# A change to a kernel

A Trainium2 kernel in Tile for eight cores. Each change is traced through the code before it is run; then its result is given, and at the end why.

## The inputs

From the reference program:

~~~python
kernel_name = 'mk_macaron_d1_jaxref_r8_d9d753'
~~~

The reference program's inputs, by name, type and shape, before any split over the cores:

~~~text
L0_attn_x: bfloat16 [32, 256, 128]
L0_attn_Wq: bfloat16 [128, 128]
L0_attn_Wk: bfloat16 [128, 128]
L0_attn_Wv: bfloat16 [128, 128]
L0_attn_Wo: bfloat16 [128, 128]
L0_attn_bo: bfloat16 [128]
L0_ffn_ln1_g: bfloat16 [128]
L0_ffn_ln1_b: bfloat16 [128]
L0_ffn_Wqkv: bfloat16 [128, 384]
L0_ffn_Wproj: bfloat16 [128, 128]
L0_ffn_ln2_g: bfloat16 [128]
L0_ffn_ln2_b: bfloat16 [128]
L0_ffn_Wgate: bfloat16 [128, 8]
L0_ffn_W1: bfloat16 [8, 128, 512]
L0_ffn_b1: bfloat16 [8, 512]
L0_ffn_W2: bfloat16 [8, 512, 128]
L0_ffn_b2: bfloat16 [8, 128]
~~~

## The kernel

This version passes the check below.

~~~python
import math
import ml_dtypes
import numpy as np
import concourse.bass as bass
from concourse import mybir
from concourse.kernels.custom_comms.mesh import tile_mesh_allgather_device
dt = mybir.dt
AF = mybir.ActivationFunctionType
ALU = mybir.AluOpType
AX = mybir.AxisListType
F32, F16, BF16 = dt.float32, dt.float16, dt.bfloat16
GROUP = [list(range(8))]
EPS = 1e-5
CAPACITY = 2048.0
def input_shard_spec():
    return {"L0_attn_x": (("core_a", "core_b", "hbm"), None, None)}
def _f32_consts():
    p = np.arange(128)
    f = (p % 64) // 8 % 4
    inv = (1.0 / 10000.0 ** (np.arange(0, 8, 2, dtype=np.float32) / np.float32(8.0))).astype(np.float32)
    ang = np.arange(256, dtype=np.float32)[None, :] * inv[f][:, None]
    cos, sin = np.cos(ang), np.sin(ang)
    sc = np.float32(1.0 / math.sqrt(8.0))
    expw = np.tile(8.0 - np.arange(8, dtype=np.float32), (128, 1))
    return np.concatenate([cos * sc, sin * sc, cos, sin, expw], axis=1).astype(np.float32)
def _bf16_consts():
    p = np.arange(128)
    ident = np.eye(128)
    tri = (p[:, None] <= p[None, :]).astype(np.float64)
    ones = np.ones((128, 128))
    return np.concatenate([ident, tri, ones], axis=1).astype(ml_dtypes.bfloat16)
BIG = 60000.0
def _f16_consts():
    sel = np.zeros((128, 4, 2, 64))
    for hp in range(2):
        sel[48 + hp, :, hp, :] = 1.0
    r = np.arange(64)
    sel[64:, :, :] = BIG * np.eye(64)[:, None, None, :]
    tq = np.zeros((128, 64))
    tk = np.zeros((128, 64))
    tq[64:] = -BIG * (r[None, :] < r[:, None])
    tk[64:] = -BIG * (r[None, :] > r[:, None])
    return np.concatenate([sel.reshape(128, 512), tq, tk], axis=1).astype(np.float16)
def kernel(tc, ins, outs):
    nc = tc.nc
    V, S, G, T = nc.vector, nc.scalar, nc.gpsimd, nc.tensor
    out = outs[0]
    PS = bass.MemoryType.PSUM
    cf_d = nc.inline_tensor(_f32_consts(), name="cf32")
    cb_d = nc.inline_tensor(_bf16_consts(), name="cbf16")
    rk_d = nc.inline_tensor(
        np.repeat((np.arange(8)[None, :] < np.arange(8)[:, None]).astype(np.float32), 8, axis=1), name="rkmask"
    )
    ch_d = nc.inline_tensor(_f16_consts(), name="cf16")
    with (
        tc.manual_schedule(engines={mybir.EngineType.PE}),
        tc.tile_pool(name="const", bufs=1) as cp,
        tc.tile_pool(name="state", bufs=1) as sp,
        tc.tile_pool(name="work", bufs=2) as wp,
        tc.tile_pool(name="small", bufs=3) as mp,
        tc.tile_pool(name="psm", bufs=2, space=PS) as psm,
        tc.tile_pool(name="pst", bufs=3, space=PS) as pst,
        tc.tile_pool(name="psx", bufs=2, space=PS) as psx,
        tc.tile_pool(name="pso", bufs=1, space=PS) as pso,
    ):
        cb = cp.tile([128, 128 * 3], BF16, name="cb")
        nc.scalar.dma_start(out=cb[:], in_=cb_d[:, :])
        xin = [cp.tile([128, 4, 128], BF16, name=f"xin{j}") for j in range(2)]
        xd = ins["L0_attn_x"][:, :, :].rearrange("b (q p) d -> p (b q) d", p=128)
        nc.sync.dma_start(out=xin[0][:], in_=xd[:, 0:4, :])
        rows = cp.tile([36, 128], BF16, name="rows")
        for i, k in enumerate(["L0_ffn_ln1_g", "L0_ffn_ln1_b", "L0_ffn_ln2_g", "L0_ffn_ln2_b"]):
            nc.sync.dma_start(out=rows[32 + i : 33 + i, :], in_=ins[k][:].rearrange("(o d) -> o d", o=1))
        nc.sync.dma_start(out=rows[0:32, :], in_=ins["L0_ffn_b1"][:, :].rearrange("e (c f) -> (e c) f", f=128))
        wqkv = cp.tile([128, 384], BF16, name="wqkv")
        nc.scalar.dma_start(out=wqkv[:], in_=ins["L0_ffn_Wqkv"][:, :])
        ch = cp.tile([128, 640], F16, name="ch")
        nc.scalar.dma_start(out=ch[:], in_=ch_d[:, :])
        cf = cp.tile([128, 1024 + 8], F32, name="cf")
        nc.scalar.dma_start(out=cf[:], in_=cf_d[:, :])
        nc.sync.dma_start(out=xin[1][:], in_=xd[:, 4:8, :])
        wproj = cp.tile([128, 128], BF16, name="wproj")
        nc.sync.dma_start(out=wproj[:], in_=ins["L0_ffn_Wproj"][:, :])
        wg = cp.tile([128, 8], BF16, name="wg")
        nc.sync.dma_start(out=wg[:], in_=ins["L0_ffn_Wgate"][:, :])
        bo = cp.tile([1, 128], BF16, name="bo")
        wa = cp.tile([128, 4, 128], BF16, name="wa")
        b2 = cp.tile([32, 4, 128], BF16, name="b2")
        rkm = cp.tile([128, 64], F32, name="rkm")
        w1 = cp.tile([128, 8, 512], BF16, name="w1")
        w2 = cp.tile([128, 8, 4, 128], BF16, name="w2")
        def load_rest():
            for e in range(0, 8, 2):
                nc.sync.dma_start(
                    out=w1[:, e : e + 2, :], in_=ins["L0_ffn_W1"][e : e + 2, :, :].rearrange("e d f -> d e f")
                )
                nc.sync.dma_start(
                    out=w2[:, e : e + 2, :, :],
                    in_=ins["L0_ffn_W2"][e : e + 2, :, :].rearrange("e (c f) d -> f e c d", f=128),
                )
                yield
            G.memset(b2[:], 0.0)
            for t in range(4):
                nc.sync.dma_start(out=b2[8 * t : 8 * t + 8, t, :], in_=ins["L0_ffn_b2"][:, :])
            yield
            pid = nc.sync.partition_id()
            nc.sync.dma_start(out=rkm[:], in_=rk_d[bass.ds(pid, 1), :].to_broadcast([128, 64]))
            yield
            for i, k in enumerate(["L0_attn_Wq", "L0_attn_Wk", "L0_attn_Wv", "L0_attn_Wo"]):
                nc.sync.dma_start(out=wa[:, i, :], in_=ins[k][:, :])
            nc.sync.dma_start(out=bo[:], in_=ins["L0_attn_bo"][:].rearrange("(o d) -> o d", o=1))
            yield
            for j in range(2):
                for hp in range(2):
                    G.tensor_copy(
                        perm(wap[:, j, :])[:, hp, :, :],
                        wa[:, j, :].rearrange("p (c h i) -> p h i c", h=2, i=8)[:, hp, :, :],
                    )
        tabs = (cf[:, 0:512], cf[:, 512:1024])
        expw = cf[:, 1024:1032]
        idb = cb[:, 0:128]
        trib = cb[:, 128:256]
        oneb = cb[:, 256:384]
        qd = [cp.tile([128, 2, 8, 256], F16, name=f"qd{j}") for j in range(3)]
        kz = [cp.tile([128, 8, 4, 2, 64], F16, name=f"kz{j}") for j in range(3)]
        kd = [cp.tile([128, 2, 8, 256], F16, name=f"kd{j}") for j in range(3)]
        qz = [cp.tile([128, 8, 4, 2, 64], F16, name=f"qz{j}") for j in range(3)]
        zsel = ch[:, 0:512].rearrange("p (o c) -> p o c", o=1).to_broadcast([128, 8, 512])
        def clear_copy(d):
            G.memset(d[:, 1, :, :].rearrange("p a t -> p (a t)").bitcast(F32), 0.0)
        def set_mask(eng, d, c0):
            m = ch[:, c0 : c0 + 64].rearrange("p (o c) -> p o c", o=1).to_broadcast([128, 32, 64])
            eng(d[:, 0, :, :].rearrange("p a (b t) -> p (a b) t", t=64), m)
        def set_select(eng, d):
            eng(d[:].rearrange("p a b h t -> p (a b h t)").rearrange("p (u c) -> p u c", c=512), zsel)
        nhalf = cp.tile([128, 8], F32, name="nhalf")
        V.memset(nhalf[:], -0.5)
        euler = cp.tile([128, 32], F32, name="euler")
        V.memset(euler[:], math.e)
        for d in (kd[0], kd[1]):
            clear_copy(d)
        id16 = cp.tile([128, 128], F16, name="id16")
        V.tensor_copy(id16[:], idb)
        id32 = cp.tile([128, 128], F32, name="id32")
        V.tensor_copy(id32[:], idb)
        scr = [nc.dram_tensor(f"scr{i}", [2, 2, 3, 8, 8, 256], F16) for i in range(12)]
        mscr = [nc.dram_tensor(f"mscr{i}", [2, 8, 4, 64], F16) for i in range(12)]
        vz = [cp.tile([128, 2, 4, 8, 18], F16, name=f"vz{j}") for j in range(2)]
        prob = [cp.tile([128, 6 * 512], F16, name=f"prob{i}") for i in range(2)]
        cols = cp.tile([128, 36], F32, name="cols")
        b1c = cols[:, 0:32].rearrange("p (e c) -> p e c", e=8)
        g1c, be1c, g2c, be2c = (cols[:, 32 + i : 33 + i] for i in range(4))
        perm = lambda a: a.rearrange("p (h i c) -> p h i c", h=2, i=8)
        wqr = cp.tile([128, 4, 128], BF16, name="wqr")
        wvf = cp.tile([128, 128], BF16, name="wvf")
        wap = cp.tile([128, 2, 128], BF16, name="wap")
        wv5 = wqkv[:].rearrange("p (c h s i) -> p s h i c", h=2, s=3, i=8)
        def prepare():
            set_mask(V.tensor_copy, kd[0], 576)
            yield
            prow = psm.tile([128, 36], BF16, tag="m", name="prow")
            T.transpose(prow[:], rows[:], idb[0:36, 0:36])
            V.tensor_copy(cols[:], prow[:])
            yield
            for j in (1, 0):
                r = perm(wqr[:, 2 * j + 1, :])
                for hp in range(2):
                    V.tensor_copy(perm(wqr[:, 2 * j, :])[:, hp, :, :], wv5[:, j, hp, :, :])
                    V.tensor_scalar(
                        out=r[:, hp, 0:4, :], in0=wv5[:, j, hp, 4:8, :], scalar1=-1.0, scalar2=None, op0=ALU.mult
                    )
                    V.tensor_copy(r[:, hp, 4:8, :], wv5[:, j, hp, 0:4, :])
            yield
            set_select(V.tensor_copy, qz[0])
            yield
            V.tensor_copy(
                wvf[:].rearrange("p (h i) -> p h i", i=8),
                wqkv[:].rearrange("p (h s i) -> p h s i", s=3, i=8)[:, :, 2, :],
            )
            for j in range(2):
                G.memset(vz[j][:].rearrange("p a b c d -> p (a b c d)").bitcast(F32), 0.0)
                for hp in range(2):
                    G.memset(vz[j][64 * hp : 64 * hp + 64, :, :, :, 9 * hp + 8 : 9 * hp + 9], 1.0)
            prepared.add(("m", 0))
            yield
            set_mask(V.tensor_copy, kd[1], 576)
            yield
            set_select(V.tensor_copy, qz[1])
            prepared.add(("m", 1))
            clear_copy(qd[0])
            yield
            set_mask(V.tensor_copy, qd[0], 512)
            yield
            set_select(V.tensor_copy, kz[0])
            prepared.add(("s", 0))
            clear_copy(qd[1])
            yield
            set_mask(V.tensor_copy, qd[1], 512)
            set_select(S.copy, kz[1])
            prepared.add(("s", 1))
            clear_copy(kd[2])
            yield
            set_mask(G.tensor_copy, kd[2], 576)
            set_select(S.copy, qz[2])
            prepared.add(("m", 2))
            yield
            clear_copy(qd[2])
            set_mask(G.tensor_copy, qd[2], 512)
            set_select(S.copy, kz[2])
            prepared.add(("s", 2))
            for t_ in prob:
                G.memset(t_[:, 2048:3072].bitcast(F32), 0.0)
            yield
        prepared = set()
        x = [sp.tile([128, 4, 128], F32, name=f"x{j}") for j in range(2)]
        xn = [sp.tile([128, 4, 128], F32, name=f"xn{j}") for j in range(2)]
        h2 = [sp.tile([128, 512], F16, name=f"h2_{j}") for j in range(2)]
        h2lo = [sp.tile([128, 512], F16, name=f"h2lo_{j}") for j in range(2)]
        saved = sp.tile([128, 8, 4, 128], F16, name="saved")
        clock, pending, beside = [0], [], []
        def later(n, fn):
            pending.append((clock[0] + n, fn))
        def slot():
            clock[0] += 1
            due = [e_ for e_ in pending if e_[0] <= clock[0]]
            for e_ in due:
                pending.remove(e_)
            for e_ in due:
                e_[1]()
            for g_ in list(beside):
                if next(g_, beside) is beside:
                    beside.remove(g_)
        def run(main):
            for _ in main:
                slot()
        def drain():
            while pending or beside:
                slot()
        def chain(*gens):
            for g_ in gens:
                yield from g_
        order = mybir.DependencyInfo(mybir.DependencyClass.NoSync, mybir.DependencyReason.DATA)
        def act(kind, *args, **kw):
            S.activation(*args, **kw)
        def stats(src, double):
            st = mp.tile([128, 2, 6], F32, tag="bst", name="bst")
            mv = mp.tile([128, 2, 2], F32, tag="mv", name="mv")
            for t in range(2):
                V.bn_stats(st[:, t, :], src[:, t, :])
            for t in range(2):
                V.bn_aggr(mv[:, t, :], st[:, t, :])
            ve = mp.tile([128, 2, 2], F32, tag="ve", name="ve")
            V.tensor_scalar(out=ve[:, 0, :], in0=mv[:, :, 1], scalar1=EPS, scalar2=None, op0=ALU.add)
            if double:
                V.tensor_scalar(
                    out=ve[:, 1, :], in0=mv[:, :, 1], scalar1=1.0 + EPS, scalar2=EPS * EPS, op0=ALU.mult, op1=ALU.add
                )
            n = 2 if double else 1
            r = mp.tile([128, 2, 2], F32, tag="r", name="r")
            G.tensor_tensor(
                out=r[:, 0:n, :], in0=ve[:, 0:n, :], in1=nhalf[:, 0 : 2 * n].rearrange("p (a t) -> p a t", t=2), op=ALU.pow
            )
            return mv, r
        def normalize(dst, src, mv, r):
            nm = mp.tile([128, 2], F32, tag="nmr", name="nmr")
            V.scalar_tensor_tensor(out=nm[:], in0=mv[:, :, 0], scalar=-1.0, in1=r, op0=ALU.mult, op1=ALU.mult)
            for t in range(2):
                S.activation(dst[:, t, :], src[:, t, :], AF.Identity, bias=nm[:, t : t + 1], scale=r[:, t : t + 1])
        def turned(src):
            p = psm.tile([128, 256], F32, tag="m", name="ptr")
            for t in range(2):
                T.transpose(p[:, 128 * t : 128 * t + 128], src[:, t, :], id32[:])
            return p
        def affine(p, gcol, bcol):
            d32 = wp.tile([128, 256], F32, tag="d32", name="d32")
            if gcol is not None:
                S.activation(d32[:], p[:], AF.Identity, bias=bcol, scale=gcol)
            else:
                S.copy(d32[:], p[:])
            return d32
        def split(hi, lo, d32):
            V.tensor_copy(hi, d32[:])
            G.tensor_tensor(out=lo, in0=d32[:], in1=hi, op=ALU.subtract)
        LOAD, TURN = 13, 8
        SC = 1.0 / math.sqrt(8.0)
        flat = lambda a: a.rearrange("p (o f) -> p o f", o=1)
        max_done, score_done = {-3, -2, -1}, {-3, -2, -1}
        def wait(n):
            for _ in range(n):
                yield
        def front(A, b, fast=False):
            ly, rope = A["ly"], A["rope"]
            idx = 4 * ly + b
            j, bb = divmod(b, 2)
            while not A["ready"][b]:
                yield
            src = A["src"][j][:, 2 * bb : 2 * bb + 2, :]
            mv, r = stats(src, rope)
            yield from wait(1 if fast else 3)
            xh = wp.tile([128, 2, 128], F32, tag="xh", name="xh")
            normalize(xh, src, mv, r[:, 1 if rope else 0, :])
            if rope:
                for t in range(2):
                    G.tensor_scalar(
                        out=xn[j][:, 2 * bb + t, :], in0=src[:, t, :], scalar1=mv[:, t, 0:1], scalar2=r[:, 0, t : t + 1],
                        op0=ALU.subtract, op1=ALU.mult,
                    )
            yield from wait(1 if fast else 4)
            p = turned(xh)
            yield
            d32 = affine(p, g1c if rope else None, be1c)
            yield
            h16 = wp.tile([128, 256], F16, tag="h16", name="h16")
            hlo = wp.tile([128, 256], F16, tag="hlo", name="hlo")
            split(h16[:], hlo[:], d32)
            hdup = wp.tile([128, 4, 2, 64], F16, tag="hdup", name="hdup")
            G.tensor_copy(hdup[:], h16[:].rearrange("p (b o k) -> p b o k", b=4, o=1).to_broadcast([128, 4, 2, 64]))
            yield from wait(1 if fast else 3)
            hl = wp.tile([128, 2, 3, 256], F16, tag="hl", name="hl")
            sd = scr[idx]
            def store(w):
                (V if fast else G).tensor_copy(hl[:, w, 2 if w else 1, :], hl[:, w, 0, :])
                for hp in range(2):
                    nc.sync.dma_start(
                        out=sd[w, hp, :, :, :, :].rearrange("s i c t -> (i c) s t"), in_=hl[64 * hp : 64 * hp + 64, w, :, :]
                    )
            if rope:
                for w in (1, 0):
                    p = psm.tile([128, 2, 256], F32, tag="m", name="pq")
                    for i in range(2):
                        T.matmul(p[:, i, :], wqr[:, 2 * w + i, :], h16[:], start=i == 0, stop=False)
                    for i in range(2):
                        T.matmul(p[:, i, :], wqr[:, 2 * w + i, :], hlo[:], start=False, stop=i == 1)
                    yield
                    t1 = wp.tile([128, 2, 256], F32, tag="t1", name="t1")
                    t3 = wp.tile([128, 256], F32, tag="t3", name="t3")
                    V.tensor_tensor(out=t1[:], in0=p[:], in1=tabs[w].rearrange("p (a t) -> p a t", a=2), op=ALU.mult)
                    (V if fast else G).tensor_tensor(out=t3[:], in0=t1[:, 0, :], in1=t1[:, 1, :], op=ALU.add)
                    if not fast:
                        yield
                    V.tensor_copy(hl[:, w, 0, :], t3[:])
                    (V if fast else G).tensor_tensor(
                        out=hl[:, w, 1 if w else 2, :], in0=t3[:], in1=hl[:, w, 0, :], op=ALU.subtract
                    )
                    store(w)
            else:
                p = psm.tile([128, 2, 256], F32, tag="m", name="pq")
                for i in range(2):
                    T.matmul(p[:, i, :], wap[:, i, :], h16[:], start=i == 0, stop=False)
                for i in range(2):
                    T.matmul(p[:, i, :], wap[:, i, :], hlo[:], start=False, stop=i == 1)
                yield
                for w in (1, 0):
                    f = 1.0 if w else SC
                    S.mul(hl[:, w, 0, :], p[:, w, :], f)
                    V.scalar_tensor_tensor(
                        out=hl[:, w, 1 if w else 2, :], in0=p[:, w, :], scalar=f, in1=hl[:, w, 0, :],
                        op0=ALU.mult, op1=ALU.subtract,
                    )
                    store(w)
            A["stored"].add(b)
            yield
            pv = psm.tile([128, 4, 128], F32, tag="m", name="pv")
            for kb in range(4):
                T.matmul(
                    pv[:, kb, :], hdup[:, kb, :, :].rearrange("p o k -> p (o k)"), wvf[:] if rope else wa[:, 2, :],
                    start=kb == 0, stop=kb == 3,
                )
            yield
            for hp in range(2):
                ps = slice(64 * hp, 64 * hp + 64)
                S.copy(
                    vz[j][ps, bb, :, :, 9 * hp : 9 * hp + 8],
                    pv[ps, :, :].rearrange("p k (c h i) -> p k c h i", h=2, i=8)[:, :, :, hp, :],
                )
        def load_maxima(A, b):
            idx = 4 * A["ly"] + b
            while b not in A["stored"] or idx - 3 not in max_done or ("m", idx % 3) not in prepared:
                yield
            n, sd = idx % 3, scr[idx]
            for hp in range(2):
                nc.sync.dma_start(
                    out=kd[n][8 * hp : 8 * hp + 8, :, :, :].rearrange("p c a t -> p c (a t)"),
                    in_=flat(sd[1, hp, 0, :, :, :].rearrange("i c t -> i (c t)")).to_broadcast([8, 2, 2048]),
                )
                nc.sync.dma_start(
                    out=qz[n][8 * hp : 8 * hp + 8, :, :, hp, :],
                    in_=sd[0, hp, 0, :, :, :].rearrange("i c (b t) -> i c b t", b=4),
                )
            A["loaded"][b] = clock[0]
        def load_scores(A, b):
            idx = 4 * A["ly"] + b
            while b not in A["loaded"] or idx - 3 not in score_done or ("s", idx % 3) not in prepared:
                yield
            n, sd = idx % 3, scr[idx]
            nc.sync.dma_start(
                out=qd[n][0:48, :, :, :].rearrange("p c a t -> p c (a t)"),
                in_=flat(sd[0, :, :, :, :, :].rearrange("h s i c t -> (h s i) (c t)")).to_broadcast([48, 2, 2048]),
            )
            for hp in range(2):
                nc.sync.dma_start(
                    out=kz[n][24 * hp : 24 * hp + 24, :, :, hp, :],
                    in_=sd[1, hp, :, :, :, :].rearrange("s i c (b t) -> (s i) c b t", b=4),
                )
            A["front"][b] = clock[0]
        def since(A, key, b, n):
            return b in A[key] and clock[0] >= A[key][b] + n
        def maxima(A, b):
            while not since(A, "loaded", b, LOAD) or 4 * A["ly"] + b - 3 not in score_done:
                yield
            for n in range(10):
                max_bank(A, b, n)
                yield
        raws = {}
        def max_bank(A, b, n):
            ly = A["ly"]
            m_ = (4 * ly + b) % 3
            gg, p = divmod(n, 5)
            if n == 0:
                raws[b] = mp.tile([128, 2, 5, 8], F32, tag="raw", name="raw")
            raw = raws[b]
            mx = psx.tile([128, 512], F32, tag="mx", name="mx")
            jobs = [(p, 3, 0), (p, 2, 256), (p, 0, 448)] if p < 4 else [(c, 1, 128 * c) for c in range(4)]
            for x_, (c, i, o) in enumerate(jobs):
                c += 4 * gg
                lw = qz[m_][:, c, i, :, :].rearrange("p h t -> p (h t)")
                if i:
                    T.matmul(
                        mx[:, o : o + 64 * i], lw, kd[m_][:, 1, c, 0 : 64 * i], start=x_ == 0, stop=False
                    )
                t0 = 64 * i
                T.matmul(
                    mx[:, o + 64 * i : o + 64 * i + 64], lw, kd[m_][:, 0, c, t0 : t0 + 64],
                    start=False, stop=x_ == len(jobs) - 1,
                )
            V.tensor_reduce(
                out=raw[:, gg, p, :], in_=mx[:].rearrange("p (s k) -> p s k", k=64), axis=AX.X, op=ALU.max, negate=True
            )
            if n == 9:
                nm = mp.tile([128, 2, 4, 4], F16, tag="nm", name="nm")
                G.tensor_copy(nm[:, :, :, 0], raw[:, :, 0:4, 7])
                V.tensor_reduce(out=nm[:, :, :, 3], in_=raw[:, :, 0:4, 0:4], axis=AX.X, op=ALU.min)
                V.tensor_reduce(out=nm[:, :, :, 2], in_=raw[:, :, 0:4, 4:7], axis=AX.X, op=ALU.min)
                V.tensor_reduce(
                    out=nm[:, :, :, 1], in_=raw[:, :, 4, :].rearrange("p g (c s) -> p g c s", s=2), axis=AX.X, op=ALU.min
                )
                ms = mscr[4 * ly + b]
                def turn():
                    pn = psm.tile([32, 128], F16, tag="m", name="pn")
                    T.transpose(pn[:], nm[:].rearrange("p g c i -> p (g c i)"), id16[:])
                    nmT = mp.tile([32, 128], F16, tag="nmT", name="nmT")
                    S.copy(nmT[:], pn[:])
                    nc.sync.dma_start(
                        out=ms[:, :, :, :].rearrange("h c i q -> (c i) h q"), in_=nmT[:].rearrange("p (h q) -> p h q", h=2)
                    )
                    nc.sync.dma_start(
                        out=qd[m_][48:50, :, :, :].rearrange("p c a t -> p c (a t)"),
                        in_=flat(ms[:, :, :, :].rearrange("h c i q -> h (c i q)")).to_broadcast([2, 2, 2048]),
                    )
                    A["maxed"][b] = clock[0]
                    max_done.add(4 * ly + b)
                later(3, turn)
        def score_bank(A, b, gg, p, pr):
            m_ = (4 * A["ly"] + b) % 3
            st = pst.tile([128, 512], F32, tag="st", name="st")
            if p < 4:
                jobs = [(p, 0, 0, 1, 0), (p, 0, 1, 3, 64), (p, 1, 2, 2, 256), (p, 2, 2, 1, 384), (p, 2, 3, 1, 448)]
            else:
                jobs = [(c, kb, kb, 1, 128 * c + 32 * (kb - 1)) for c in range(4) for kb in (1, 3)]
            for x_, (c, kb, qb, n, o) in enumerate(jobs):
                c += 4 * gg
                t0 = 64 * qb
                T.matmul(
                    st[:, o : o + 64 * n], kz[m_][:, c, kb, :, :].rearrange("p h t -> p (h t)"),
                    qd[m_][:, 0 if kb == qb else 1, c, t0 : t0 + 64 * n], start=x_ == 0, stop=x_ == len(jobs) - 1,
                )
            if p < 4:
                act("exp", pr[:, 512 * p : 512 * p + 512], st[:], AF.Exp)
            else:
                zp = pr[:, 2048:3072].rearrange("p (s z q) -> p s z q", z=2, q=64)
                act("exp", zp[:, :, 1, :], st[:].rearrange("p (s q) -> p s q", q=64), AF.Exp)
        def pv_pair(b, gg, p, pr, po):
            j, bb = divmod(b, 2)
            c = 4 * gg + p
            o, z = 512 * p, 2048 + 256 * p
            first = c == 0
            for qt, kb, o_ in (
                (0, 0, o), (0, 1, z), (1, 0, o + 128), (1, 1, o + 256), (1, 2, o + 384), (1, 3, z + 128),
            ):
                T.matmul(
                    po[:, qt, c, :], pr[:, o_ : o_ + 128], vz[j][:, bb, kb, c, :], start=first, stop=c == 7 and kb == 3,
                )
                first = False
        def weigh(b, po, wo, bias, emit):
            po4 = po[:].rearrange("p a c (h i) -> p a (c h) i", h=2)
            rl = mp.tile([128, 2, 16, 1], F32, tag="rl", name="rl")
            V.reciprocal(rl[:], po4[:, :, :, 8:9])
            on = wp.tile([128, 2, 16, 8], F16, tag="on", name="on")
            V.tensor_tensor(out=on[:], in0=po4[:, :, :, 0:8], in1=rl[:].to_broadcast([128, 2, 16, 8]), op=ALU.mult)
            def turn():
                pt = psm.tile([128, 256], F16, tag="m", name="pt")
                for qb in range(2):
                    T.transpose(pt[:, 128 * qb : 128 * qb + 128], on[:, qb, :, :].rearrange("p h i -> p (h i)"), id16[:])
                oT = wp.tile([128, 256], F16, tag="oT", name="oT")
                S.copy(oT[:], pt[:])
                def out_():
                    py = psm.tile([128, 2, 128], F32, tag="m", name="py")
                    for qb in range(2):
                        T.matmul(py[:, qb, :], oT[:, 128 * qb : 128 * qb + 128], wo, start=qb == 0, stop=qb == 1 and bias is None)
                    if bias is not None:
                        T.matmul(
                            py[:], oneb[0:1, :], bias.rearrange("p (o d) -> p o d", o=1).to_broadcast([1, 2, 128]),
                            start=False, stop=True,
                        )
                    emit(b, py)
                later(3, out_)
            later(4, turn)
        def scores(A, seqs, prev=None):
            po = A.get("po")
            for u in range(2 * seqs[0], 2 * seqs[-1] + 2):
                b, gg = divmod(u, 2)
                while not since(A, "front", b, LOAD) or not since(A, "maxed", b, TURN):
                    yield
                pr = prob[u % 2]
                for p in range(5):
                    score_bank(A, b, gg, p, pr)
                    if gg == 1 and p == 4:
                        score_done.add(4 * A["ly"] + b)
                    weigh_step(A, p)
                    yield
                A["prev"] = (b, gg, pr)
        def scores_end(A):
            for p in range(4):
                weigh_step(A, p)
                yield
        def weigh_step(A, p):
            if A.get("prev") is None or p == 4:
                return
            b, gg, pr = A["prev"]
            if gg == 0 and p == 0:
                A["po"] = pso.tile([128, 2, 8, 18], F32, tag="po", name="po")
            pv_pair(b, gg, p, pr, A["po"])
            if p == 3:
                A["prev"] = None
                if gg == 1:
                    weigh(b, A["po"], A["wo"], A["bias"], A["emit"])
        def tl(tag, dtype=F32):
            return mp.tile([128, 4, 8], dtype, tag=tag, name=tag)
        bc = lambda a: a.rearrange("p (t o) -> p t o", o=1).to_broadcast([128, 4, 8])
        ew = expw.rearrange("p (o e) -> p o e", o=1).to_broadcast([128, 4, 8])
        def onehot(src, mxv, tag):
            w = tl(tag + "w")
            V.tensor_tensor(out=w[:], in0=src, in1=bc(mxv), op=ALU.is_equal)
            V.tensor_tensor(out=w[:], in0=w[:], in1=ew, op=ALU.mult)
            wm = mp.tile([128, 4], F32, tag=tag + "m", name=tag + "m")
            V.tensor_reduce(out=wm[:], in_=w[:], axis=AX.X, op=ALU.max)
            oh = tl(tag + "o")
            V.tensor_tensor(out=oh[:], in0=w[:], in1=bc(wm[:]), op=ALU.is_equal)
            return oh
        def route(j, pg, chosen, done):
            lg = tl("lg")
            V.tensor_copy(lg[:], pg[:])
            mx1 = mp.tile([128, 4], F32, tag="mx1", name="mx1")
            V.tensor_reduce(out=mx1[:], in_=lg[:], axis=AX.X, op=ALU.max)
            ex = tl("ex")
            V.tensor_tensor(out=ex[:], in0=lg[:], in1=bc(mx1[:]), op=ALU.subtract)
            ee = tl("ee")
            if j == 0:
                S.activation(ee[:], ex[:], AF.Exp)
            oh1 = onehot(lg[:], mx1[:], "o1")
            l2 = tl("l2")
            V.scalar_tensor_tensor(out=l2[:], in0=oh1[:], scalar=-3e38, in1=lg[:], op0=ALU.mult, op1=ALU.add)
            mx2 = mp.tile([128, 4], F32, tag="mx2", name="mx2")
            V.tensor_reduce(out=mx2[:], in_=l2[:], axis=AX.X, op=ALU.max)
            oh2 = onehot(l2[:], mx2[:], "o2")
            mkb = mp.tile([128, 4, 8], BF16, tag=f"mkb{j}", name="mkb")
            V.tensor_tensor(out=mkb[:], in0=oh1[:], in1=oh2[:], op=ALU.add)
            chosen(mkb)
            def gates():
                sm = mp.tile([128, 4], F32, tag="sm", name="sm")
                V.tensor_reduce(out=sm[:], in_=ee[:], axis=AX.X, op=ALU.add)
                rs_ = mp.tile([128, 4], F32, tag="rs_", name="rs_")
                V.reciprocal(rs_[:], sm[:])
                ge = mp.tile([128, 4, 8], F32, tag=f"ge{j}", name="ge")
                V.tensor_tensor(out=ge[:], in0=ee[:], in1=bc(rs_[:]), op=ALU.mult)
                V.tensor_tensor(out=ge[:], in0=ge[:], in1=mkb[:], op=ALU.mult)
                done(ge)
            def power():
                G.tensor_tensor(out=ee[:], in0=euler[:].rearrange("p (t e) -> p t e", t=4), in1=ex[:], op=ALU.pow)
                later(11, gates)
            later(*((3, power) if j else (1, gates)))
        def ffn(ly, finish, ready, src):
            A = {
                "ly": ly, "rope": True, "wo": wproj[:], "bias": None, "ready": ready, "src": src,
                "stored": set(), "loaded": {}, "front": {}, "maxed": {},
            }
            ge, mkb, kept = {}, {}, {}
            def emit(b, py):
                j, bb = divmod(b, 2)
                xs = xn[j][:, 2 * bb : 2 * bb + 2, :]
                cs = slice(256 * bb, 256 * bb + 256)
                V.tensor_tensor(out=xs, in0=xs, in1=py[:], op=ALU.add)
                mv, r = stats(xs, False)
                box = {}
                def s1():
                    box["xh"] = wp.tile([128, 2, 128], F32, tag="xh", name="xh")
                    normalize(box["xh"], xs, mv, r[:, 0, :])
                def s2():
                    box["p"] = turned(box["xh"])
                def s3():
                    box["d"] = affine(box["p"], g2c, be2c)
                def s4():
                    split(h2[j][:, cs], h2lo[j][:, cs], box["d"])
                    if bb == 1:
                        A["h2"].add(j)
                def s5():
                    pg = psm.tile([128, 4, 8], F32, tag="m", name="pg")
                    for t in range(4):
                        ts_ = slice(128 * t, 128 * t + 128)
                        T.matmul(pg[:, t, :], h2[j][:, ts_], wg[:], start=t == 0, stop=False)
                    for t in range(4):
                        ts_ = slice(128 * t, 128 * t + 128)
                        T.matmul(pg[:, t, :], h2lo[j][:, ts_], wg[:], start=False, stop=t == 3)
                    later(1, lambda: route(j, pg, lambda m_: mkb.update({j: m_}), lambda g_: ge.update({j: g_})))
                for n, fn in ((3, s1), (7, s2), (8, s3), (9, s4)):
                    later(n, fn)
                if bb == 1:
                    later(13, s5)
            A["emit"], A["h2"] = emit, set()
            def settle():
                while len(mkb) < 2:
                    yield
                yield from wait(7)
                tot = psm.tile([128, 8], F32, tag="m", name="tot")
                for t in range(8):
                    T.matmul(tot[:], oneb, mkb[t // 4][:, t % 4, :], start=t == 0, stop=t == 7)
                mine = mp.tile([128, 8], F32, tag="mine", name="mine")
                V.tensor_copy(mine[:], tot[:])
                every = mp.tile([128, 8, 8], F32, tag="every", name="every")
                tile_mesh_allgather_device(tc, every[:], mine[:], "R p f -> S p R f", replica_groups=GROUP)
                yield
                pcs = []
                for j in range(2):
                    pc = psm.tile([128, 4, 8], F32, tag="m", name="pc")
                    T.matmul(pc[:], trib, mkb[j][:], start=True, stop=False)
                    for d in range(1, 4):
                        T.matmul(pc[:, d:4, :], oneb, mkb[j][:, 0 : 4 - d, :], start=False, stop=j == 0 and d == 3)
                    if j:
                        for t in range(4):
                            T.matmul(
                                pc[:], oneb, mkb[0][:, t : t + 1, :].to_broadcast([128, 4, 8]), start=False, stop=t == 3
                            )
                    cn = mp.tile([128, 4, 8], F32, tag=f"cn{j}", name="cn")
                    V.tensor_copy(cn[:], pc[:])
                    pcs.append(cn)
                    yield
                for _ in range(16):
                    yield
                while len(ge) < 2:
                    yield
                wev = mp.tile([128, 8, 8], F32, tag="wev", name="wev")
                V.tensor_tensor(out=wev[:], in0=every[:], in1=rkm[:].rearrange("p (r e) -> p r e", r=8), op=ALU.mult)
                off = mp.tile([128, 8], F32, tag="off", name="off")
                V.tensor_reduce(out=off[:], in_=wev[:].rearrange("p r e -> p e r"), axis=AX.X, op=ALU.add)
                lim = mp.tile([128, 1, 8], F32, tag="lim", name="lim")
                V.tensor_scalar(out=lim[:, 0, :], in0=off[:], scalar1=-1.0, scalar2=CAPACITY, op0=ALU.mult, op1=ALU.add)
                keep = {}
                for j in (1, 0):
                    keep[j] = tl(f"keep{j}")
                    V.tensor_tensor(out=keep[j][:], in0=pcs[j][:], in1=lim[:].to_broadcast([128, 4, 8]), op=ALU.is_le)
                    gk = mp.tile([128, 4, 8], F32, tag=f"gk{j}", name="gk")
                    V.tensor_tensor(out=gk[:], in0=ge[j][:], in1=keep[j][:], op=ALU.mult)
                    kept[j] = gk
                yield
                kp = mp.tile([128, 4, 8], F16, tag="kp", name="kp")
                V.tensor_copy(kp[:], keep[0][:])
                for j in (1, 0):
                    pgt = psm.tile([32, 128], F32, tag="m", name="pgt")
                    T.transpose(pgt[:], kept[j][:].rearrange("p t e -> p (t e)"), id32[:])
                    geT = mp.tile([32, 128], F16, tag=f"geT{j}", name="geT")
                    V.tensor_copy(geT[:], pgt[:])
                    yield
                    if j == 0:
                        while A["saved"] < 8:
                            yield
                        for e in range(0, 8, 2):
                            V.tensor_tensor(
                                out=saved[:, e : e + 2, :, :], in0=saved[:, e : e + 2, :, :],
                                in1=kp[:, :, e : e + 2].rearrange("p t (e o) -> p e t o", o=1).to_broadcast([128, 2, 4, 128]),
                                op=ALU.mult,
                            )
                            yield
                    pb2 = psm.tile([128, 4, 128], F32, tag="m", name="pb2")
                    T.matmul(pb2[:], geT[:], b2[:], start=True, stop=j == 1)
                    if j == 0:
                        for e in range(8):
                            T.matmul(pb2[:], id16[:], saved[:, e, :, :], start=False, stop=e == 7)
                        yield
                    V.tensor_tensor(out=xn[j][:], in0=xn[j][:], in1=pb2[:], op=ALU.add)
                    yield
                finish(0)
            A["settle"], A["saved"] = settle, 0
            def moe():
                units = [(j, e) for j in range(2) for e in range(8)]
                pe = None
                for i in range(17):
                    if i < 16:
                        j, e = units[i]
                        while j not in A["h2"]:
                            yield
                        hm = prob[i % 2][:, 0:2048].rearrange("p (c t) -> p c t", c=4)
                    if i:
                        pj, pe_ = units[i - 1]
                        phm = prob[(i - 1) % 2][:, 0:2048].rearrange("p (c t) -> p c t", c=4)
                        while pj not in (ge if pj == 0 else kept):
                            yield
                        pe = psx.tile([128, 4, 128], F32, tag="mx", name="pe")
                    for c in range(4):
                        if i < 16:
                            ph = pst.tile([128, 512], F32, tag="st", name="ph")
                            T.matmul(ph[:], w1[:, e, 128 * c : 128 * c + 128], h2[j][:], start=True, stop=True)
                            S.activation(hm[:, c, :], ph[:], AF.Gelu, bias=b1c[:, e, c : c + 1])
                        if i:
                            for f in range(4):
                                T.matmul(
                                    pe[:, c, :], phm[:, f, 128 * c : 128 * c + 128], w2[:, pe_, f, :],
                                    start=c == 0 and f == 0, stop=c == 3 and f == 3,
                                )
                            if c == 3 and pj == 0:
                                V.tensor_tensor(
                                    out=saved[:, pe_, :, :], in0=pe[:],
                                    in1=ge[0][:, :, pe_ : pe_ + 1].to_broadcast([128, 4, 128]), op=ALU.mult,
                                )
                                A["saved"] += 1
                            elif c == 3:
                                for t in range(4):
                                    V.scalar_tensor_tensor(
                                        out=xn[1][:, t, :], in0=pe[:, t, :], scalar=kept[1][:, t, pe_ : pe_ + 1],
                                        in1=xn[1][:, t, :], op0=ALU.mult, op1=ALU.add,
                                    )
                        yield
                finish(1)
            A["moe"] = moe
            return A
        def finish_first(j):
            V.scalar_tensor_tensor(out=x[j][:], in0=xn[j][:], scalar=0.5, in1=xin[j][:], op0=ALU.mult, op1=ALU.add)
            for bb in range(2):
                A2["ready"][2 * j + bb] = True
        def emit_mid(b, py):
            j, bb = divmod(b, 2)
            xs = x[j][:, 2 * bb : 2 * bb + 2, :]
            V.tensor_tensor(out=xs, in0=xs, in1=py[:], op=ALU.add)
            A3["ready"][b] = True
        od = out[:, :, :].rearrange("(r b) (q p) d -> p r (b q) d", r=8, p=128)
        def finish_last(j):
            xo = sp.tile([128, 512], BF16, name=f"xo{j}")
            V.scalar_tensor_tensor(
                out=xo[:].rearrange("p (t d) -> p t d", t=4), in0=xn[j][:], scalar=0.5, in1=x[j][:],
                op0=ALU.mult, op1=ALU.add,
            )
            gat = kd[j][:].rearrange("p a c t -> p (a c t)").rearrange("p (r f) -> p r f", r=8).bitcast(BF16)
            tile_mesh_allgather_device(tc, gat, xo[:], "R p f -> S p R f", replica_groups=GROUP)
            for r in range(8):
                nc.sync.dma_start(
                    out=od[:, r, 4 * j : 4 * j + 4, :], in_=gat[:, r, :].rearrange("p (t d) -> p t d", t=4)
                )
        A1 = ffn(0, finish_first, [True] * 4, xin)
        A2 = {
            "ly": 1, "rope": False, "wo": wa[:, 3, :], "bias": bo[0:1, :], "emit": emit_mid, "ready": [False] * 4,
            "src": x, "stored": set(), "loaded": {}, "front": {}, "maxed": {},
        }
        A3 = ffn(2, finish_last, [False] * 4, x)
        beside.append(prepare())
        beside.append(front(A1, 1, fast=True))
        run(front(A1, 0, fast=True))
        layers = [(A, b) for A in (A1, A2, A3) for b in range(4)]
        beside.append(chain(*(load_maxima(*l) for l in layers)))
        beside.append(chain(*(load_scores(*l) for l in layers)))
        beside.append(chain(front(A1, 2), front(A1, 3)))
        beside.append(load_rest())
        run(maxima(A1, 0))
        run(maxima(A1, 1))
        for k in range(2):
            beside.append(chain(*(front(A, b) for A in (A2, A3) for b in (k, 2 + k))))
        beside.append(chain(*(maxima(*l) for l in layers[2:])))
        run(scores(A1, range(4)))
        beside.append(scores_end(A1))
        beside.append(A1["settle"]())
        run(A1["moe"]())
        run(scores(A2, range(4)))
        beside.append(scores_end(A2))
        run(scores(A3, range(4)))
        beside.append(scores_end(A3))
        beside.append(A3["settle"]())
        run(A3["moe"]())
        drain()
~~~

## The check

Each version is built for the chip and then run in the instruction-level simulator with its race detector on. The run must end, and the outputs must be finite and agree with the reference within bounds. A version can fail by a data race, a semaphore race, a deadlock, NaN or inf, wrong values, a read of memory that it has not written, or a refusal by the build. The simulator fills memory that was never written with NaN and refuses most reads of bytes that still belong to an earlier tile. Tile gives a tile its slot at its first write; tiles of one tag take their slots in the order in which the code first writes them, while other ready work may be reordered; a deadlock over slots is found when the kernel is built. The race detector takes semaphore waits and drains, with what follows from them, as order. Queue order serves between TensorE's matmuls and transposes, except in the row-tile case below; on another engine it does not order a compute instruction's write after an earlier compute instruction's read, whatever the distance. It also counts as data races, when nothing orders them, two engines on one PSUM bank and 32-partition quadrant, reads included; two matmuls from different row tiles of one tiling mode into one bank and quadrant; and two Pool instructions in which different Q7 cores both read or both write the same 16 partitions, the cores being counted from each operand's start partition. A wait on an engine's compute instruction covers its earlier compute instructions. Most reads of SBUF or PSUM bytes last written under another tensor's name are refused, padding included.

## Change 1, to the kernel above

~~~diff
--- before.py
+++ after.py
@@ -53,7 +53,7 @@
     )
     ch_d = nc.inline_tensor(_f16_consts(), name="cf16")
     with (
-        tc.manual_schedule(engines={mybir.EngineType.PE}),
+        tc.manual_schedule(engines={mybir.EngineType.PE, mybir.EngineType.Activation, mybir.EngineType.DVE}),
         tc.tile_pool(name="const", bufs=1) as cp,
         tc.tile_pool(name="state", bufs=1) as sp,
         tc.tile_pool(name="work", bufs=2) as wp,
~~~

### Trace

1. The diff has one hunk: `tc.manual_schedule(engines={...})` grows from PE alone to PE, Activation and DVE. No buffer, shape, tag, index or operand changes. What changes is the freedom to reorder: ACT and DVE instructions now issue in the order the code emits them, as PE's already did.

2. Data hazards first. Could a fixed order lose a wait? Tile still derives its dependencies from the accesses, and every read follows its write in code order. An order equal to code order satisfies those edges, so values and races are not the concern.

3. The remaining edges are slot releases. A tile's first write must wait for every accessor of the slot's previous tile. If such an accessor comes later in code, the old schedule could pull it forward, but an in-order engine cannot. The tag to examine is `"m"` in `psm`, with `bufs=2`, whose tiles include `ptr`, `pq`, `pv`, `pg`, `pn`, `pt`, `py`. Several are written in one slot and read in the next: `p = turned(xh)` / `yield` / `affine(...)`, and `pv` / `yield` / `S.copy(vz...)`.

4. Within `slot()`, due `pending` callbacks run before `beside` generators. Question: can two `"m"` tiles be live at a slot boundary while a pending callback then writes a third?

5. First trips: the fast fronts 0 and 1. Main emits `ptr` of front 0 and front 1 emits its own in the following slot; main then emits `affine` before any new `"m"` write. `pq` follows the same pattern, each front reading its tile before writing the next. `prow` is written and read in one step. Nothing is pending, so this start-up holds.

6. Middle: the A2 fronts 0 and 1 run in lockstep after `finish_first(0)`, and two tiles cross a boundary after `turned`, `pq` and `pv`. Their first `pn` comes only after `LOAD` = 13, ten banks and `later(3, turn)`, when those fronts are finished. For fronts 2 and 3 the boundaries also miss that turn (about 10, 5 and 3 slots away). No collision there.

7. Now A2 scores; set clock 0 at the first bank of b=0. Maxima advance one b per 10 slots and each `maxed` arrives exactly 8 before need, so b0 to b3 occupy main clocks 0–9, 10–19, 20–29, 30–39. For b=3, `maxima` waits on score 4, done at 9; it runs 10–19, its turn is at 22, and 22+8=30. The `front` stamp for b=3 at 10 gives 23, so there is no stall.

8. Weighing of b=1 occurs at unit 4, p=3, clock 23; `later(4, turn)` gives 27 and `later(3, out_)` gives 30. `emit_mid` sets `A3["ready"][1]` at 30. For b=2 the numbers are 33, 37, 40. For b=3 the main loop ends at clock 40, `scores_end` takes 41–44, `weigh` runs at 44 and `turn` is due at 48.

9. `front(A3, 1)` in chain k=1 starts at 30: normalize 33, `turned` 37, affine 38, split 39, first `pq` 42, t1 at 43, store and second `pq` 45→ recount: 42 `pq`, 43 t1, 44 store and second `pq`, 45 t1, 46 store, 47 `pv`, 48 vz copies. `front(A3, 2)` in chain k=0 follows `front(A3, 0)` (started 20, ended 38) and starts at 40: normalize 43, `turned` 47, affine 48.

10. So after clock 47 both `"m"` slots are held: `ptr` of front 2 and `pv` of front 1. At clock 48 the pending `turn` of b=3 runs first: `pt = psm.tile(...)`, `T.transpose(pt...)`, then `S.copy(oT[:], pt[:])`. Only afterwards do the generators emit `S.activation(d32[:], p[:], AF.Identity...)` and `S.copy(vz..., pv...)`.

11. Both releasing reads are on ACT, behind `S.copy(oT, pt)`. That copy needs the PE transpose, which needs a free slot, which needs one of those ACT reads. With PE alone fixed, ACT could take `affine` first; with ACT in code order the cycle closes. The Trainium skill's PSUM page also describes ScalarE's queue as strict FIFO, so nothing passes the blocked copy at run time either.

12. Other places: `xh` (two buffers) stays at two live tiles in the spans counted, and `st` is read in the slot that writes it. DVE adds no needed fault.

13. Weighing: data order is sound, but the slot cycle on `"m"` follows from the code order itself and is independent of timing. The forecast is that the build finds a deadlock over `psm` slots.

Verdict before the run: it deadlocks (chance of passing: 5 in 100).

### Result

The version deadlocked.

~~~text
concourse.bass_interp.DeadlockException: Deadlock detected!
Tile pt_3490 (needed by I-3491, InstMatmult from kernel.py::503) is waiting for a slot of tag 'm' of pool 'psm' (bufs=2); all of that tag's slots are held by ptr_3482, pv_3485.
If the tiles on a line above must be live at the same time, raise bufs= for their tag or give some of them another tag.
Core 0, ins I-3492, InstMatmult from kernel.py::503 deadlocked waiting for instruction I-3491, InstMatmult from kernel.py::503 to start in instruction I-3492
Core 0, ins I-3494, InstTensorCopy from kernel.py::505 deadlocked waiting for instruction I-3492, InstMatmult from kernel.py::503 to complete in instruction I-3494
Core 0, ins I-3494, InstTensorCopy from kernel.py::505 deadlocked waiting for instruction I-3491, InstMatmult from kernel.py::503 to complete in instruction I-3494
Core 0, ins I-3496, InstActivation from kernel.py::277 deadlocked waiting for instruction I-3494, InstTensorCopy from kernel.py::505 to start in instruction I-3496
Core 0, ins I-3497, InstTensorCopy from kernel.py::372 deadlocked waiting for instruction I-3496, InstActivation from kernel.py::277 to start in instruction I-3497
Core 0, ins I-3498, InstTensorCopy from kernel.py::372 deadlocked waiting for instruction I-3497, InstTensorCopy from kernel.py::372 to start in instruction I-3498
Core 0, ins I-3501, InstMatmult from kernel.py::428 deadlocked waiting for instruction I-3492, InstMatmult from kernel.py::503 to start in instruction I-3501
Core 0, ins I-3502, InstMatmult from kernel.py::432 deadlocked waiting for instruction I-3501, InstMatmult from kernel.py::428 to start in instruction I-3502
Core 0, ins I-3503, InstMatmult from kernel.py::428 deadlocked waiting for instruction I-3501, InstMatmult from kernel.py::428 to start in instruction I-3503
Core 0, ins I-3503, InstMatmult from kernel.py::428 deadlocked waiting for instruction I-3502, Ins
~~~

## Trying a fix

Steps 10 and 11 found it: the message's pt_3490 waits on tag 'm' of psm, bufs=2, held by ptr_3482 and pv_3485. A third bank is needed; all eight are taken, so pst gives one, since each `st` or `ph` is read in the step that writes it.

~~~diff
--- before.py
+++ after.py
@@ -59,6 +59,6 @@
         tc.tile_pool(name="work", bufs=2) as wp,
         tc.tile_pool(name="small", bufs=3) as mp,
-        tc.tile_pool(name="psm", bufs=2, space=PS) as psm,
-        tc.tile_pool(name="pst", bufs=3, space=PS) as pst,
+        tc.tile_pool(name="psm", bufs=3, space=PS) as psm,
+        tc.tile_pool(name="pst", bufs=2, space=PS) as pst,
         tc.tile_pool(name="psx", bufs=2, space=PS) as psx,
         tc.tile_pool(name="pso", bufs=1, space=PS) as pso,
~~~

Two fronts can each carry one "m" tile over a slot boundary, and `pn`, `pt` and `py` are read in the callback that writes them, so three buffers suffice. The callbacks that carry `ptr` or `pg` run after the fronts of their layer. PSUM stays at 3 + 2 + 2 + 1 = 8 banks, and two `st` buffers cannot block code order. The risk left is a later deadlock on a work or small tag, or a race, hidden so far. Chance of passing: 86 in 100.

The patched version passed the check.

The pass confirms that three `"m"` and two `"st"` slots keep the build out of deadlock with PE, Activation and DVE all in code order; the patched version was not run on a chip. The patch cures the fault, gives up the third `st`/`ph` buffer and keeps the whole change. "A third bank is needed" is likely too strong: code that emits one of the ACT reads that free a slot ahead of `S.copy(oT[:], pt[:])` would also break this cycle, untested.

## Why change 1 failed

A tile's first write waits for every accessor of its slot's previous tile, and an engine in `manual_schedule` cannot move such an accessor ahead of what the code emits before it. Slots and the code order of ACT decide the case. Before the change ACT was outside the set, so the scheduler could issue the freeing reads ahead of the blocked copy, although the code emitted the same order.

On a chip. The build stops while the instructions are being ordered, so no program exists and nothing reaches a chip.

The trace in hindsight. The forecast was right, and steps 10 and 11 decided it.

Step 7, "so there is no stall", is false. Let moe end at clock E, where `finish(1)` readies A2's fronts 2 and 3. Both store at E+14; b=2 loads at E+15, starts maxima at E+28, turns at E+40 and scores at E+48. Step 6's 10, 5 and 3 put b=0's `pn` at E+18, so its scores start at E+26, and b=2 stalls two slots past E+46. Step 7's b=3 maxima then run 12–21 with the turn at 24, not 10–19 and 22. The clocks of steps 8 to 10, except the 20 and 38 of `front(A3, 0)`, shift by two together, and the collision stays.

The patched version keeps DVE in the set and passes, which agrees with step 12 for this split of the banks. DVE without Activation was not run.

To carry over. When an engine is added to `manual_schedule`, check each slot-limited tag for a new tile that finds every slot held. The build deadlocks if an instruction of that engine that writes the tile, or waits on it directly or through other engines, is emitted before accesses of the same engine without which no holder's slot is freed.
